# A change to a kernel

A Trainium2 kernel in Tile for eight cores. Each change is traced through the code before it is run; then its result is given, and at the end why.

## The inputs

From the reference program:

~~~python
kernel_name = 'mk_early_fusion_d1_tok_img1024_r4_4a9458'
~~~

The reference program's inputs, by name, type and shape, before any split over the cores:

~~~text
x: bfloat16 [64, 3, 64, 64]
txt: bfloat16 [64, 128, 256]
L0_tok_W: bfloat16 [256, 768]
L0_tok_b: bfloat16 [256]
L0_tok_pos_emb: bfloat16 [16, 256]
L0_attn_qkv_w: bfloat16 [768, 256]
L0_attn_qkv_b: bfloat16 [768]
L0_attn_fc_w: bfloat16 [256, 256]
L0_attn_fc_b: bfloat16 [256]
L0_ffn_w_ln1: bfloat16 [256]
L0_ffn_Wq: bfloat16 [256, 1024]
L0_ffn_Wkva: bfloat16 [256, 64]
L0_ffn_Wkvb: bfloat16 [32, 512]
L0_ffn_Wo: bfloat16 [1024, 256]
L0_ffn_w_ln2: bfloat16 [256]
L0_ffn_Wgate: bfloat16 [256, 8]
L0_ffn_expert_bias: bfloat16 [8]
L0_ffn_Wg: bfloat16 [8, 256, 128]
L0_ffn_Wu: bfloat16 [8, 256, 128]
L0_ffn_Wd: bfloat16 [8, 128, 256]
L0_ffn_sWg: bfloat16 [1, 256, 128]
L0_ffn_sWu: bfloat16 [1, 256, 128]
L0_ffn_sWd: bfloat16 [1, 128, 256]
~~~

## The kernel

This version passes the check below. Parts that the changes do not touch are left out, as marked.

~~~python
import numpy as np
from concourse import mybir
F32 = mybir.dt.float32
F16 = mybir.dt.float16
BF16 = mybir.dt.bfloat16
ALU = mybir.AluOpType
ACT = mybir.ActivationFunctionType
AX = mybir.AxisListType
NB = 8
T = 144
N = NB * T
NT = 9
EPS = 1e-5
GB = 2
NG = NB // GB
W = GB * T
NEG = -60000.0
def input_shard_spec():
    c = ("core_a", "core_b", "hbm")
    return {"x": (c, None, None, None), "txt": (c, None, None)}
def _consts():
    p = np.arange(128)
    parts16, off16, o = [], {}, 0
    def add(name, a):
        nonlocal o
        a = np.asarray(a, np.float32).reshape(128, -1)
        off16[name] = (o, a.shape[1])
        parts16.append(a)
        o += a.shape[1]
    add("ident", np.eye(128))
    e2 = np.zeros((128, 4, 128))
    for j in range(4):
        for t in range(4):
            e2[32 * j + 4 * t + j, t, :] = 1
    add("e2", e2)
    eimg = np.zeros((128, 2, 128))
    sel = np.zeros((128, 2, 128))
    for g in range(2):
        for c in range(128):
            eimg[g * 8 + c // 16, g, c] = 1
            for r in range(4):
                sel[c, g, 32 * r + g * 8 + c // 16] = 1
    e2c = e2.copy()
    for j in range(4):
        for c in (1, 2, 3):
            e2c[32 * j + 15 + c, :, 32 * c : 32 * c + 32] = 1
    add("e2c", e2c)
    add("m4c", np.stack([np.where(p < 32 * c, NEG, 0) for c in (1, 2, 3)], 1))
    b3 = np.zeros((128, 128))
    r3 = np.zeros((128, T))
    for j in range(4):
        for c in (1, 2, 3):
# ... lines 53 to 89 left out
def kernel(tc, ins, outs):
# ... lines 91 to 95 left out
    mm = nc.tensor.matmul
    V, S, G = nc.vector, nc.scalar, nc.gpsimd
    with (
        tc.sbuf_pool(name="const", bufs=1) as cp,
        tc.sbuf_pool(name="big", bufs=1) as bp,
        tc.sbuf_pool(name="work", bufs=2) as wp,
        tc.sbuf_pool(name="ppool", bufs=4) as ppool,
        tc.sbuf_pool(name="gp", bufs=2) as gp,
        tc.psum_pool(name="ps", bufs=2) as ps,
    ):
        S.preload_act_table_set("natural_log_exp_and_others")
        def dma(eng, o_, i_):
            eng.dma_start(out=o_, in_=i_)
        early = bp.tile([128, 8192], BF16, name="early", tag="early")
# ... lines 110 to 112 left out
        c32 = cp.tile([128, c32np.shape[1]], F32, name="c32")
        c16 = cp.tile([128, c16np.shape[1]], F16, name="c16")
        hb = bp.tile([128, NB, 256], BF16, name="hb", tag="hb")
        stg = bp.tile([128, 6144], BF16, name="stg", tag="STG")
# ... lines 117 to 119 left out
        rows = cp.tile([128, 1800], BF16, name="rows")
        pose = cp.tile([128, 256], BF16, name="pose")
# ... lines 122 to 135 left out
        RO = {}
# ... lines 137 to 144 left out
        wkva = cp.tile([128, 2, 64], BF16, name="wkva")
        dma(nc.sync, wkva[:], ins["L0_ffn_Wkva"].rearrange("(a p) d -> p a d", p=128))
        wkvb = cp.tile([64, 512], BF16, name="wkvb")
        for r in range(2):
            dma(nc.sync, wkvb[32 * r : 32 * r + 32, :], ins["L0_ffn_Wkvb"][:, :])
        wo = cp.tile([128, 4, 256], BF16, name="wo")
# ... lines 151 to 153 left out
        wgate = cp.tile([128, 2, 8], BF16, name="wgate")
        dma(nc.sync, wgate[:], ins["L0_ffn_Wgate"].rearrange("(a p) d -> p a d", p=128))
        wg = cp.tile([128, 9, 2, 128], BF16, name="wg")
        wu = cp.tile([128, 9, 2, 128], BF16, name="wu")
        wd = cp.tile([128, 9, 256], BF16, name="wd")
# ... lines 159 to 164 left out
        def C(name):
            o, w = off16[name]
            return c16[:, o : o + w]
        ident32 = c32[:, 0:128]
        cosT, sinT = c32[:, 128:272], c32[:, 272:416]
        mlo = c32[:, 416:417]
        ident16 = C("ident")
        bm8 = C("bm8").rearrange("p (h d) -> p h d", d=32)
        bm8g = bm8.unsqueeze(1)
        identb = cp.tile([128, 128], BF16, name="identb")
        V.tensor_copy(out=identb[:], in_=ident32)
        def pmm(shape=None, dt=F32):
            return ps.tile(shape or [128, 512], dt, name="pm", tag="mm")
        def evac(eng, o_, i_):
            if eng == "s":
                S.copy(out=o_, in_=i_)
            else:
                V.tensor_copy(out=o_, in_=i_)
        for k in range(6):
            (V if k % 2 else G).tensor_copy(
                out=xs2[:, k],
                in_=xs[:, k // 2, (k % 2) * 512 : (k % 2) * 512 + 512].rearrange("q (p n w) -> q n p w", p=8, n=4),
            )
        PT = bp.tile([128, 6, 32, 4], BF16, name="PT")
        tokT = bp.tile([128, 6, 256], BF16, name="tokT", tag="tokT")
# ... lines 190 to 193 left out
        for k in range(6):
            evac("v" if k % 2 else "s", PT[:, k].rearrange("p m n -> p n m"), pt[:, k])
        for half in range(2):
            pt = pmm([128, 3, 256], BF16)
            for k in range(3):
                for a in range(2):
                    kk = half * 3 + k
                    nc.tensor.transpose(out=pt[:, k, a * 128 : a * 128 + 128], in_=tokw[:, a, kk * 128 : kk * 128 + 128], identity=identb[:])
            evac("s" if half else "v", tokT[:, half * 3 : half * 3 + 3], pt[:])
        pimg = pmm([128, 256])
        mm(out=pimg[:], lhsT=C("selpos"), rhs=pose[:], start=True, stop=False)
        mm(out=pimg[:], lhsT=C("r0"), rhs=RO["L0_tok_b"], start=False, stop=False)
        for k in range(6):
            mm(out=pimg[:], lhsT=PT[:, k].rearrange("p m n -> p (m n)"), rhs=tokT[:, k, :], start=False, stop=(k == 5))
        h = bp.tile([128, NT, 256], F32, name="h")
        evac("v", h[:, 0], pimg[:])
        wQ = cp.tile([128, 2, 16, 2, 16], BF16, name="wQ")
        wK = cp.tile([128, 2, 16, 2, 16], BF16, name="wK")
        wV = cp.tile([128, 2, 16, 16], BF16, name="wV")
# ... lines 213 to 221 left out
        bQK = cp.tile([128, 2, 16, 2, 16], BF16, name="bQK")
        bV = cp.tile([128, 16, 16], BF16, name="bV")
# ... lines 224 to 236 left out
        cols = cp.tile([128, 16], F32, name="cols")
        evac("v", cols[:, 0:12], pcol[:, 0:12])
        V.tensor_scalar(out=cols[:, 12:16], in0=cols[:, 4:8], scalar1=mlo, scalar2=None, op0=ALU.mult)
        stat = bp.tile([128, NT, 6], F32, name="stat")
        mv1 = bp.tile([128, NT, 2], F32, name="mv1")
        rs1 = bp.tile([128, NT], F32, name="rs1")
        mvg = bp.tile([128, 2, NG, 3, 2], F32, name="mvg")
        V.memset(mvg[:], 1.0)
        xn = bp.tile([128, NT, 256], F32, name="xn")
        xTh = bp.tile([128, 2, N], F16, name="xTh")
        xTl = bp.tile([128, 2, N], F16, name="xTl")
        xrT = xTh
        xmT = xTl[:].rearrange("p k (g n) -> p k g n", g=NG)
        OT = bp.tile([128, 4, N], F16, name="OT")
        nh6 = cp.tile([128, 6], F32, name="nh6")
        V.memset(nh6[:], -0.5)
        def stats(o_, src, q, i):
            V.bn_stats(out=stat[q, i], in_=src)
            V.bn_aggr(out=o_, in_=stat[q, i])
        def ln1_stats(*idx):
            for i in idx:
                stats(mv1[:, i], h[:, 0] if i == 0 else hb[:, i - 1], slice(0, 128), i)
            n_ = len(idx)
            sl = slice(idx[0], idx[0] + n_)
            tv = wp.tile([128, 3], F32, name="tv", tag="tv")
            V.tensor_scalar(out=tv[:, 0:n_], in0=mv1[:, sl, 1], scalar1=EPS, scalar2=None, op0=ALU.add)
            G.tensor_tensor(out=rs1[:, sl], in0=tv[:, 0:n_], in1=nh6[:, 0:n_], op=ALU.pow)
        def ln1_apply(*idx):
            for i in idx:
                src = h[:, 0] if i == 0 else hb[:, i - 1]
                V.tensor_scalar(out=xn[:, i], in0=src, scalar1=mv1[:, i, 0:1], scalar2=rs1[:, i : i + 1], op0=ALU.subtract, op1=ALU.mult)
        def ln1_T(*idx):
# ... lines 269 to 274 left out
            for k in range(2):
                if idx == (0,):
                    hi, lo = (x_[:, k, :, 0:16] for x_ in xv)
                    src = pt[:, k, 0].rearrange("p (b n) -> p b n", n=16)
                else:
                    hi, lo = (x_[:, k, idx[0] - 1 : idx[0] + 1, 16:T] for x_ in xv)
                    src = pt[:, k]
                S.copy(out=hi, in_=src)
                V.tensor_tensor(out=lo, in0=src, in1=hi, op=ALU.subtract)
            for i in idx:
                src = h[:, 0] if i == 0 else hb[:, i - 1]
                G.tensor_tensor(out=h[:, i], in0=src, in1=xn[:, i], op=ALU.add)
        def ln1(g):
            idx = (1 + 2 * g, 2 + 2 * g)
            ln1_stats(*idx)
            yield
            ln1_apply(*idx)
            yield
            ln1_T(*idx)
            yield
        OTi = {}
        def image_cols(key, g):
            oi = gp.tile([128, 4, GB, 16], F16, name="OTi", tag="OTi", bufs=2)
            G.tensor_copy(out=oi[:], in_=OT[:, :, g * W : g * W + W].rearrange("p t (b n) -> p t b n", n=T)[:, :, :, 0:16])
            OTi[key] = oi
        def pieces(g):
            for bi in range(GB):
                yield bi, slice(0, 128), 1 + GB * g + bi
            yield 2, slice(32 * g, 32 * g + 32), 0
        def outproj(g, key, w_, bias, dst, prev, z):
            pf = pmm([128, 2, 256])
            for bi in range(GB):
                c0 = (GB * g + bi) * T + 16
                for t in range(4):
                    mm(out=pf[:, bi], lhsT=OT[:, t, c0 : c0 + 128], rhs=w_[:, t], start=(t == 0), stop=(t == 3 and bias is None))
                if bias is not None:
                    mm(out=pf[:, bi], lhsT=C("r0"), rhs=bias, start=False, stop=True)
            ti = slice(1 + GB * g, 1 + GB * g + GB)
# ... lines 313 to 315 left out
            for t in range(4):
                mm(out=pi[q], lhsT=OTi[key][:, t].rearrange("p b n -> p (b n)"), rhs=w_[:, t], start=(t == 0), stop=(t == 3 and bias is None))
            if bias is not None:
                mm(out=pi[q], lhsT=C("r0")[:, 0:32], rhs=bias, start=False, stop=True)
            V.tensor_tensor(out=dst[q, 0], in0=pi[q], in1=prev[q, 0], op=ALU.add)
            for s_, q_, i in pieces(g):
                stats(mvg[q_, z, g, s_], dst[q_, i], q_, i)
        def fc(g):
            outproj(g, (1, g), fcT, RO["L0_attn_fc_b"], h, h, 0)
            yield
            tv = wp.tile([128, 2, 3], F32, name="tv2", tag="tv2")
# ... lines 327 to 329 left out
            rg = wp.tile([128, 2, 3], F32, name="rg", tag="rg")
            G.tensor_tensor(out=rg[:].rearrange("p a b -> p (a b)"), in0=tv[:].rearrange("p a b -> p (a b)"), in1=nh6[:], op=ALU.pow)
            yield
            xr = wp.tile([128, 3, 256], F32, name="xr", tag="xr")
# ... lines 334 to 348 left out
        lg = bp.tile([128, NG, 3, 8], F32, name="lg")
        V.memset(lg[:], 0.0)
        comb = cp.tile([128, NG, 3, 128], F16, name="comb")
        combT = bp.tile([128, N], F16, name="combT", tag="tokT")
        obi = bp.tile([128, 256], BF16, name="obi")
        def wo_gate(g):
            outproj(g, (2, g), wo, None, xn, xn, 1)
            yield
            tv = wp.tile([128, 3], F32, name="tv", tag="tv")
            mu, v_ = mvg[:, 1, g, :, 0], mvg[:, 1, g, :, 1]
            V.tensor_tensor(out=tv[:], in0=mu, in1=mu, op=ALU.mult)
            V.scalar_tensor_tensor(out=tv[:], in0=tv[:], scalar=EPS, in1=v_, op0=ALU.add, op1=ALU.add)
            rg = wp.tile([128, 3], F32, name="rg1", tag="rg1")
            G.tensor_tensor(out=rg[:], in0=tv[:], in1=nh6[:, 0:3], op=ALU.pow)
            yield
            xm = wp.tile([128, 3, 256], F32, name="xm", tag="xr")
            for s_, q, i in pieces(g):
                V.tensor_scalar(out=xm[q, s_], in0=xn[q, i], scalar1=rg[q, s_ : s_ + 1], scalar2=None, op0=ALU.mult)
            for s_, q, i in pieces(g):
                G.tensor_tensor(out=h[q, i], in0=h[q, i], in1=xn[q, i], op=ALU.add)
            yield
            q = slice(32 * g, 32 * g + 32)
            for k in range(2):
                kc = slice(k * 128, k * 128 + 128)
                pt = pmm([128, W])
                for bi in range(GB):
                    nc.tensor.transpose(out=pt[:, bi * 128 : bi * 128 + 128], in_=xm[:, bi, kc], identity=ident32)
                nc.tensor.transpose(out=pt[:, 256:288], in_=xm[q, 2, kc], identity=ident32[q, q])
                S.activation(out=xmT[:, k, g], in_=pt[:], func=ACT.Copy, bias=0.0, scale=cols[:, 10 + k : 11 + k])
            yield
            pg = pmm([128, 3, 8])
            for s_, q_, i in pieces(g):
                n_ = q_.stop - q_.start
                for k in range(2):
                    mm(out=pg[q_, s_], lhsT=xmT[:, k, g, s_ * 128 : s_ * 128 + n_], rhs=wgate[:, k], start=(k == 0), stop=False)
                mm(out=pg[q_, s_], lhsT=C("r0")[:, 0:n_], rhs=RO["L0_ffn_expert_bias"], start=False, stop=True)
            V.tensor_copy(out=lg[:, g, 0:2], in_=pg[:, 0:2])
            V.tensor_copy(out=lg[q, g, 2], in_=pg[q, 2])
            yield
            l3 = lg[:, g]
            m1 = wp.tile([128, 3], F32, name="m1", tag="m1")
            m2 = wp.tile([128, 3], F32, name="m2", tag="m2")
            eq = wp.tile([128, 3, 8], F32, name="eq", tag="eq")
            l2 = wp.tile([128, 3, 8], F32, name="l2", tag="l2")
            bc = lambda a: a[:].unsqueeze(2).to_broadcast([128, 3, 8])
            V.tensor_reduce(out=m1[:], in_=l3, axis=AX.X, op=ALU.max)
            V.tensor_tensor(out=eq[:], in0=l3, in1=bc(m1), op=ALU.is_ge)
            V.scalar_tensor_tensor(out=l2[:], in0=eq[:], scalar=-1e30, in1=l3, op0=ALU.mult, op1=ALU.add)
            V.tensor_reduce(out=m2[:], in_=l2[:], axis=AX.X, op=ALU.max)
            V.tensor_tensor(out=eq[:], in0=l3, in1=bc(m2), op=ALU.is_ge)
            V.tensor_tensor(out=l2[:], in0=l3, in1=bc(m1), op=ALU.subtract)
            S.activation(out=l2[:], in_=l2[:], func=ACT.Exp)
            yield
            V.tensor_tensor(out=l2[:], in0=l2[:], in1=eq[:], op=ALU.mult)
            V.tensor_reduce(out=m2[:], in_=l2[:], axis=AX.X, op=ALU.add)
            V.reciprocal(out=m2[:], in_=m2[:])
            V.tensor_tensor(out=comb[:, g, :, 0:8], in0=l2[:], in1=bc(m2), op=ALU.mult)
            yield
            yield
            pc = pmm([128, W])
            for bi in range(GB):
                mm(out=pc[:, bi * 128 : bi * 128 + 128], lhsT=comb[:, g, bi], rhs=ident16, start=True, stop=True)
            mm(out=pc[:, 256:288], lhsT=comb[q, g, 2], rhs=ident16[q, q], start=True, stop=True)
            S.copy(out=combT[:, g * W : g * W + W], in_=pc[:])
            yield
        mbuf = []
        def moe(g):
            if not mbuf:
                mbuf.append(bp.tile([128, 2, 9, W], F16, name="hh", tag="STG"))
                mbuf.append(bp.tile([128, 2, 8, 512], BF16, name="every_all", tag="early"))
            hh, ev = (m_[:, g % 2] for m_ in mbuf)
            for e in range(9):
                pg = ps.tile([128, 2, 512], F32, name="pg", tag="S")
                for z, w in enumerate((wg, wu)):
                    for k in range(2):
                        mm(out=pg[:, z, 0:W], lhsT=w[:, e, k], rhs=xmT[:, k, g], start=(k == 0), stop=(k == 1))
                sg = wp.tile([128, W], F16, name="sg", tag="sg", bufs=3)
                S.activation(out=sg[:], in_=pg[:, 0, 0:W], func=ACT.Silu)
                if e < 8:
                    pc = pmm()
                    mm(out=pc[:, 0:W], lhsT=C("e8")[:, e * 128 : e * 128 + 128], rhs=combT[:, g * W : g * W + W], start=True, stop=True)
                    sc = wp.tile([128, W], F16, name="sc", tag="sc", bufs=3)
                    V.tensor_tensor(out=sc[:], in0=pc[:, 0:W], in1=sg[:], op=ALU.mult)
                else:
                    sc = sg
                V.tensor_tensor(out=hh[:, e], in0=pg[:, 1, 0:W], in1=sc[:], op=ALU.mult)
                yield
            py = ps.tile([128, 2, 256], F32, name="py", tag="po", bufs=1)
            pyi = ps.tile([128, 256], F32, name="pyi", tag="pz", bufs=1)
            q = slice(32 * g, 32 * g + 32)
            for bi in range(GB):
                for e in range(9):
                    mm(out=py[:, bi], lhsT=hh[:, e, bi * 128 : bi * 128 + 128], rhs=wd[:, e], start=(e == 0), stop=(e == 8))
            for e in range(9):
                mm(out=pyi[q], lhsT=hh[:, e, 256:288], rhs=wd[:, e], start=(e == 0), stop=(e == 8))
            ob = wp.tile([128, 512], BF16, name="ob", tag="ob", bufs=2)
            V.tensor_tensor(out=ob[:].rearrange("p (b d) -> p b d", b=2), in0=py[:], in1=h[:, 1 + GB * g : 1 + GB * g + GB], op=ALU.add)
            V.tensor_tensor(out=obi[q], in0=pyi[q], in1=h[q, 0], op=ALU.add)
            dst = out.rearrange("(r b) n d -> n r b d", r=8)
            def share(every, mine):
                with tc.collective(replica_groups=[list(range(8))], shared_outs=[every], sems=1) as cc:
                    (recv,) = cc.sems
                    inc = cc.remote_dma_broadcast_einops(every, mine, remote_sem=recv, repeat="R p f -> S p R f")
                    cc.wait_inc(recv, inc, acquire=[every])
            share(ev, ob[:])
            for bi in range(GB):
                (nc.sync, nc.scalar)[bi % 2 if g == NG - 1 else 0].dma_start(out=dst[16:T, :, GB * g + bi, :], in_=ev[:, :, bi * 256 : bi * 256 + 256])
            if g == NG - 1:
                evi = bp.tile([128, 8, 256], BF16, name="evi", tag="hb")
                share(evi[:], obi[:])
                for b in range(NB):
                    (nc.sync, nc.scalar)[b % 2].dma_start(out=dst[0:16, :, b, :], in_=evi[16 * b : 16 * b + 16])
            yield
        M4 = [cp.tile([128, GB, 4, 32], F16, name=f"M4_{i}") for i in range(2)]
        bdb = [cp.tile([128, 3, 4, GB, 4, 16], F16, name=f"bdb{i}") for i in range(3)]
        bdr = [cp.tile([128, 1, GB, 4, 16], F16, name=f"bdr{i}") for i in range(3)]
# ... lines 465 to 471 left out
        def bd(dst, src, nt, nb, eng):
            for j in range(4):
                q = slice(32 * j, 32 * j + 32)
                iv = src[q, 0:nt, 0:W].rearrange("p t (b n) -> p t b n", n=T)[:, :, :, 0:16]
                eng[j % len(eng)].tensor_copy(out=dst[q, 0:nt, :, j, :], in_=iv)
        def block(bi):
            return slice(bi * T, bi * T + T)
        def bn(ap, nb):
            return ap.rearrange("p (b n) -> p b n", b=nb)
        def bcast(ap, p_, n_):
            return ap.unsqueeze(1).to_broadcast([p_, GB, n_])
        nb = GB
        mTs = {}
        def maxima(key, hf, terms, causal):
            mx = wp.tile([128, GB, 8], F32, name="mx", tag="mx")
            mxd = wp.tile([128, GB, 16], F16, name="mxd", tag="mxd")
            def image():
                kn = 16 if causal else T
                si = pmm()
                if causal:
                    mm(out=si[:, 0 : nb * 16], lhsT=ident16, rhs=bcast(C("dSi"), 128, 16), start=True, stop=False, skip_group_check=True)
                for bi in range(nb):
                    for tt in range(2):
                        t = 2 * hf + tt
                        for ti, (Q, Qb, K, Kb, ksh) in enumerate(terms):
                            mm(
                                out=si[64 * tt : 64 * tt + 64, bi * kn : bi * kn + kn],
                                lhsT=Qb[:, t, bi].rearrange("p a c -> p (a c)"),
                                rhs=K[:, 0 if ksh else t, bi * T : bi * T + kn],
                                start=(ti == 0 and not causal),
                                stop=(ti == len(terms) - 1),
                                skip_group_check=True,
                            )
                mxi = wp.tile([128, GB], F32, name="mxi", tag="mxi")
                V.tensor_reduce(out=mxi[:], in_=bn(si[:, 0 : nb * kn], nb), axis=AX.X, op=ALU.max)
                V.scalar_tensor_tensor(
                    out=mxd[:],
                    in0=mxi[:].unsqueeze(2).to_broadcast([128, nb, 16]),
                    scalar=-1.0,
                    in1=bcast(C("msk16"), 128, 16),
                    op0=ALU.mult,
                    op1=ALU.mult,
                )
            for k_ in range(4):
                tt, half = divmod(k_, 2)
                t = 2 * hf + tt
                st = ps.tile([128, 2, 512], F32, name="st", tag="S")
                if causal:
                    for jj in range(2):
                        q = slice(32 * (half * 2 + jj), 32 * (half * 2 + jj) + 32)
                        mm(
                            out=bn(st[:, jj, 0:W], nb)[:, :, 48:T],
                            lhsT=C("b3")[q],
                            rhs=bcast(C("r3")[q, 48:T], 32, T - 48),
                            start=True,
                            stop=False,
                            skip_group_check=True,
                        )
                    for jj in range(2):
                        for r in range(4):
                            q = slice(32 * r, 32 * r + 32)
                            mm(
                                out=bn(st[q, jj, 0:W], nb)[:, :, 16 + 32 * r : 48 + 32 * r],
                                lhsT=ident16[q, q],
                                rhs=bcast(C("dS")[q], 32, 32),
                                start=False,
                                stop=False,
                                skip_group_check=True,
                            )
                for bi in range(nb):
                    for ti, (Q, Qb, K, Kb, ksh) in enumerate(terms):
                        for jj in range(2):
                            q = slice(32 * (half * 2 + jj), 32 * (half * 2 + jj) + 32)
                            mm(
                                out=st[:, jj, block(bi)],
                                lhsT=Q[q, t, bi * T + 16 : bi * T + T],
                                rhs=K[q, 0 if ksh else t, block(bi)],
                                start=(ti == 0 and not causal),
                                stop=(ti == len(terms) - 1),
                                skip_group_check=True,
                            )
                    if bi < nb - 1:
                        yield
                V.tensor_reduce(
                    out=mx[:, :, 2 * k_ : 2 * k_ + 2].rearrange("p b j -> p j b"),
                    in_=st[:, :, 0:W].rearrange("p j (b n) -> p j b n", n=T),
                    axis=AX.X,
                    op=ALU.max,
                )
                if k_ == 2:
                    image()
                yield
            m4 = M4[hf]
            V.tensor_scalar(
                out=m4[:, :, :, 8 * hf : 8 * hf + 8],
                in0=mx[:].unsqueeze(2).to_broadcast([128, nb, 4, 8]),
                scalar1=-1.0,
                scalar2=None,
                op0=ALU.mult,
            )
            yield
            pm = pmm()
            for bi in range(nb):
                mm(out=pm[:, bi * T + 16 : bi * T + T], lhsT=m4[:, bi].rearrange("p a c -> p (a c)"), rhs=ident16, start=True, stop=True)
            mm(out=bn(pm[:, 0:W], nb)[:, :, 0:16], lhsT=C("sel")[:, hf * 128 : hf * 128 + 128], rhs=mxd[:], start=True, stop=True)
            mT = wp.tile([128, W], F16, name="mT", tag="mT")
            S.copy(out=mT[:], in_=pm[:, 0:W])
            mTs[key, hf] = mT
            yield
        def probs(key, hf, terms, Vt, Vi, scale, causal):
            c0 = key[1] * W
            mT = mTs[key, hf]
            n0 = 16 if causal else 0
            n = T - n0
            Wt = nb * n
            Pi = ppool.tile([128, W], F16, name="Pi", tag="Pi", bufs=2)
            si = pmm()
            mm(out=si[:, 0:W], lhsT=C("eimg")[:, hf * 128 : hf * 128 + 128], rhs=mT[:], start=True, stop=False, skip_group_check=True)
            if causal:
                mm(out=bn(si[:, 0:W], nb)[:, :, 0:16], lhsT=ident16, rhs=bcast(C("dTi"), 128, 16), start=False, stop=False, skip_group_check=True)
            for bi in range(nb):
                for tt in range(2):
                    t = 2 * hf + tt
                    for ti, (Q, Qb, K, Kb, ksh) in enumerate(terms):
                        mm(
                            out=si[64 * tt : 64 * tt + 64, block(bi)],
                            lhsT=Kb[:, 0 if ksh else t, bi].rearrange("p a c -> p (a c)"),
                            rhs=Q[:, t, block(bi)],
                            start=False,
                            stop=(ti == len(terms) - 1),
                            skip_group_check=True,
                        )
            S.activation(out=Pi[:], in_=si[:, 0:W], func=ACT.Exp, scale=scale)
            Ps = {}
            def pv(tt):
                t = 2 * hf + tt
                po = ps.tile([128, 512], F32, name="po", tag="po", bufs=1)
                pz = ps.tile([128, 512], F32, name="pz", tag="pz", bufs=1)
                hb_ = tt * 4
                for bi in range(nb):
                    for src in range(2):
                        for dst in (1, 0):
                            for j in range(4):
                                q = slice(32 * j, 32 * j + 32)
                                if src == 0:
                                    rhs = Ps[tt, j // 2][:, j % 2, bi * n : bi * n + n]
                                    lw = (Vt[:, bi, t * 4 + j, :], C("ones"))[dst]
                                    cs = slice(bi * T + n0, bi * T + T)
                                else:
                                    rhs = Pi[:, block(bi)]
                                    lw = (Vi[:, bi, t * 4 + j, :], C("bm8")[:, (hb_ + j) * 32 : (hb_ + j) * 32 + 32])[dst]
                                    cs = block(bi)
                                mm(out=(po, pz)[dst][q, cs], lhsT=lw, rhs=rhs, start=(src == 0), stop=(src == 1), skip_group_check=True)
                zs = wp.tile([128, W], F32, name="zs", tag="f1")
                S.activation(out=zs[:], in_=pz[:, 0:W], func=ACT.Ln)
                S.activation(out=zs[:], in_=zs[:], func=ACT.Exp, scale=-1.0)
                V.tensor_tensor(out=OT[:, t, c0 : c0 + W], in0=po[:, 0:W], in1=zs[:], op=ALU.mult)
            for k_ in range(4):
                tt, half = divmod(k_, 2)
                t = 2 * hf + tt
                st = ps.tile([128, 2, 512], F32, name="st", tag="S")
                for jj in range(2):
                    q = slice(32 * (half * 2 + jj), 32 * (half * 2 + jj) + 32)
                    mm(
                        out=st[:, jj, 0:Wt],
                        lhsT=C("e2c" if causal else "e2")[q, t * 128 : t * 128 + 128],
                        rhs=bn(mT[q, :], nb)[:, :, n0:T],
                        start=True,
                        stop=False,
                        skip_group_check=True,
                    )
                for bi in range(nb):
                    for ti, (Q, Qb, K, Kb, ksh) in enumerate(terms):
                        for jj in range(2):
                            q = slice(32 * (half * 2 + jj), 32 * (half * 2 + jj) + 32)
                            mm(
                                out=st[:, jj, bi * n : bi * n + n],
                                lhsT=K[q, 0 if ksh else t, bi * T + 16 : bi * T + T],
                                rhs=Q[q, t, bi * T + n0 : bi * T + T],
                                start=False,
                                stop=(ti == len(terms) - 1 and not causal),
                                skip_group_check=True,
                            )
                    if bi < nb - 1:
                        yield
                if causal:
                    for jj in range(2):
                        for r in range(4):
                            q = slice(32 * r, 32 * r + 32)
                            mm(
                                out=bn(st[q, jj, 0:Wt], nb)[:, :, 32 * r : 32 * r + 32],
                                lhsT=ident16[q, q],
                                rhs=bcast(C("dT")[q], 32, 32),
                                start=False,
                                stop=True,
                                skip_group_check=True,
                            )
                P = ppool.tile([128, 2, W], F16, name="P", tag="P")
                S.activation(out=P[:, :, 0:Wt], in_=st[:, :, 0:Wt], func=ACT.Exp, scale=scale)
                Ps[tt, half] = P
                if k_ == 2:
                    pv(0)
                yield
            yield
            pv(1)
            if hf == 1:
                image_cols(key, key[1])
            yield
        ab = {}
        def gtile(name, shape, bufs=3):
            return gp.tile(shape, F16, name=name, tag=name, bufs=bufs)
        def qkv1(gi):
            bb = bdb[gi % 3]
            b0, nb = GB * gi, GB
            cs = slice(b0 * T, b0 * T + W)
            QH, QL, K2 = (gtile(n_, [128, 4, W]) for n_ in ("gA", "gB", "gC"))
            for t in range(4):
                for wt, z in ((wQ, 0), (wK, 1)):
                    pq = pmm()
                    for k in range(2):
                        lw = wt[:, k, 4 * t : 4 * t + 4].rearrange("p a b c -> p (a b c)")
                        mm(out=pq[:, 0:W], lhsT=lw, rhs=xTh[:, k, cs], start=(k == 0), stop=False)
                        mm(out=pq[:, 0:W], lhsT=lw, rhs=xTl[:, k, cs], start=False, stop=(k == 1))
                    if z == 0:
                        S.activation(out=QH[:, t, 0:W], in_=pq[:, 0:W], func=ACT.Identity, bias=cols[:, t : t + 1], scale=1.0)
                        V.scalar_tensor_tensor(out=QL[:, t, 0:W], in0=pq[:, 0:W], scalar=cols[:, t : t + 1], in1=QH[:, t, 0:W], op0=ALU.add, op1=ALU.subtract)
                    else:
                        hm = wp.tile([128, W], F16, name="hm", tag="hm")
                        S.activation(out=hm[:, 0:W], in_=pq[:, 0:W], func=ACT.Identity, bias=cols[:, 12 + t : 13 + t], scale=mlo)
                        V.scalar_tensor_tensor(out=K2[:, t, 0:W], in0=pq[:, 0:W], scalar=cols[:, 4 + t : 5 + t], in1=hm[:, 0:W], op0=ALU.add, op1=ALU.subtract)
                    yield
            Vt, Vi = (gtile(n_, [128, GB, 16, 32]) for n_ in ("gVt", "gVi"))
            ximg = gtile("ximg", [128, 2, 2, 128], 2)
            vimg = gtile("vimg", [128, 16, 2, 16], 2)
            for q_, xT in enumerate((xTh, xTl)):
                iv = xT[:, :, cs].rearrange("p k (b n) -> p k b n", n=T)[:, :, :, 0:16]
                G.tensor_copy(out=ximg[:, q_, :, 0 : nb * 16].rearrange("p k (b n) -> p k b n", n=16), in_=iv)
            def vproj(pv, lw, np_):
                for k in range(2):
                    for q_ in range(2):
                        mm(out=pv, lhsT=lw(q_, k), rhs=wV[:, k], start=(k == 0 and q_ == 0), stop=False)
                mm(out=pv, lhsT=C("r0")[:, 0:np_], rhs=bV[:], start=False, stop=True)
            np_ = nb * 16
            pvi = pmm([128, 16, 16])
            vproj(pvi[0:np_], lambda q_, k: ximg[:, q_, k, 0:np_], np_)
            S.copy(out=vimg[0:np_, :, 0], in_=pvi[0:np_])
            V.tensor_tensor(out=vimg[0:np_, :, 1], in0=pvi[0:np_], in1=vimg[0:np_, :, 0], op=ALU.subtract)
            for bi in range(nb):
                pv = pmm([128, 16, 16])
                vproj(pv[:], lambda q_, k: (xTh, xTl)[q_][:, k, (b0 + bi) * T + 16 : (b0 + bi) * T + T], 128)
                S.copy(out=Vt[:, bi, :, 0:16], in_=pv[:])
                V.tensor_tensor(out=Vt[:, bi, :, 16:32], in0=pv[:], in1=Vt[:, bi, :, 0:16], op=ALU.subtract)
                pr = pmm()
                mm(out=pr[:], lhsT=C("rep")[0:np_, bi * 128 : bi * 128 + 128], rhs=vimg[0:np_].rearrange("p h a d -> p (h a d)"), start=True, stop=True)
                V.tensor_tensor(
                    out=Vi[:, bi].rearrange("p (g h) d -> p g (h d)", g=2),
                    in0=pr[:].rearrange("p (g c) -> p g c", g=2),
                    in1=C("bm8").unsqueeze(1).to_broadcast([128, 2, 256]),
                    op=ALU.mult,
                )
                yield
            for z, src in enumerate((QH, QL, K2)):
                bd(bb[:, z], src, 4, nb, (V, G))
            ab[1, gi] = ([(QH, bb[:, 0], K2, bb[:, 2], False), (QL, bb[:, 1], K2, bb[:, 2], False)], Vt, Vi)
            yield
        def proj2(gi):
            bb, br = bdb[(NG + gi) % 3], bdr[(NG + gi) % 3]
            b0, nb = GB * gi, GB
            cs = slice(b0 * T, b0 * T + W)
            QN, QR, KN = (gtile(n_, [128, 4, W]) for n_ in ("gA", "gB", "gC"))
            KR = gtile("gD", [128, 1, W])
            Vt, Vi = (gtile(n_, [128, GB, 16, 32]) for n_ in ("gVt", "gVi"))
            lat = gtile("lat", [64, W], 2)
            lrep = gtile("lrep", [64, GB, 8, 16], 2)
            cb = cosT.unsqueeze(1).to_broadcast([128, nb, T])
            sb = sinT.unsqueeze(1).to_broadcast([128, nb, T])
            def proj(po_, w):
                for k in range(2):
                    mm(out=po_, lhsT=w(k), rhs=xrT[:, k, cs], start=(k == 0), stop=(k == 1))
            def rope(dst, wa, ws):
                pa = pmm()
                proj(pa[:, 0:W], wa)
                ra = wp.tile([128, GB, T], F32, name="ra", tag="f1")
                V.tensor_tensor(out=ra[:, 0:nb], in0=pa[:, 0:W].rearrange("p (b n) -> p b n", n=T), in1=cb, op=ALU.mult)
                pb = pmm()
                proj(pb[:, 0:W], ws)
                rb = wp.tile([128, GB, T], F32, name="rb", tag="f2")
                V.tensor_tensor(out=rb[:, 0:nb], in0=pb[:, 0:W].rearrange("p (b n) -> p b n", n=T), in1=sb, op=ALU.mult)
                G.tensor_tensor(out=dst, in0=ra[:, 0:nb].rearrange("p b n -> p (b n)"), in1=rb[:, 0:nb].rearrange("p b n -> p (b n)"), op=ALU.add)
            pl = pmm()
            proj(pl[0:64, 0:W], lambda k: wkL[:, k].rearrange("p a c -> p (a c)"))
            S.copy(out=lat[:, 0:W], in_=pl[0:64, 0:W])
            V.tensor_tensor(out=lat[32:64, 0:W], in0=pl[32:64, 0:W], in1=lat[32:64, 0:W], op=ALU.subtract)
            lv_ = lat[:, 0:W].rearrange("p (b n) -> p b n", n=T)[:, :, 0:16]
            G.tensor_copy(out=lrep[:, 0:nb], in_=lv_.unsqueeze(2).to_broadcast([64, nb, 8, 16]))
            rope(KR[:, 0, 0:W], lambda k: wkR[:, k].rearrange("p a c -> p (a c)"), lambda k: wkS[:, k].rearrange("p a b c -> p (a b c)"))
            bd(br, KR, 1, nb, (G, V))
            yield
            for t in range(4):
                pk = pmm()
                mm(out=pk[:, 0:W], lhsT=wkvb[:, t * 128 : t * 128 + 128], rhs=lat[:, 0:W], start=True, stop=True)
                S.copy(out=KN[:, t, 0:W], in_=pk[:, 0:W])
                pq = pmm()
                proj(pq[:, 0:W], lambda k: wqN[:, k, 4 * t : 4 * t + 4].rearrange("p a c -> p (a c)"))
                S.copy(out=QN[:, t, 0:W], in_=pq[:, 0:W])
                rope(QR[:, t, 0:W], lambda k: wqR[:, k, 4 * t : 4 * t + 4].rearrange("p a c -> p (a c)"), lambda k: wqS[:, k, 4 * t : 4 * t + 4].rearrange("p a b c -> p (a b c)"))
                yield
            for bi in range(nb):
                pv = pmm()
                mm(out=pv[:], lhsT=lat[:, bi * T + 16 : bi * T + T], rhs=wkvb[:], start=True, stop=True)
                S.copy(out=Vt[:, bi], in_=pv[:].rearrange("p (h d) -> p h d", d=32))
                pv2 = pmm()
                mm(out=pv2[:], lhsT=lrep[:, bi].rearrange("p a c -> p (a c)"), rhs=wkvb[:], start=True, stop=True)
                V.tensor_tensor(
                    out=Vi[:, bi].rearrange("p (g h) d -> p g (h d)", g=2),
                    in0=pv2[:].rearrange("p (g c) -> p g c", g=2),
                    in1=C("bm8").unsqueeze(1).to_broadcast([128, 2, 256]),
                    op=ALU.mult,
                )
                yield
            for z, src in enumerate((QN, QR, KN)):
                bd(bb[:, z], src, 4, nb, (V, G))
            ab[2, gi] = ([(QN, bb[:, 0], KN, bb[:, 2], False), (QR, bb[:, 1], KR, br, True)], Vt, Vi)
            yield
        def drain(*gens):
            gens = list(gens)
            while gens:
                for g_ in list(gens):
                    if next(g_, gens) is gens:
                        gens.remove(g_)
        units = [(a, g, hf) for a in (1, 2) for g in range(NG) for hf in range(2)]
        def mgen(n):
            a, g, hf = units[n]
            if hf == 0:
                finish((qkv1, proj2)[a - 1], g)
            yield from maxima((a, g), hf, ab[a, g][0], a == 2)
        def pgen(n):
            a, g, hf = units[n]
            terms, Vt, Vi = ab[a, g]
            yield from probs((a, g), hf, terms, Vt, Vi, (0.25, 0.125)[a - 1], a == 2)
        aux = {}
        def finish(fn, g):
            drain(aux.pop((fn, g), iter(())))
        def once(fn, *args):
            fn(*args)
            yield
        fcDD = cp.tile([128, 2, 16, 2, 16], BF16, name="fcDD")
        wqN = cp.tile([128, 2, 16, 32], BF16, name="wqN")
        wqR = cp.tile([128, 2, 16, 32], BF16, name="wqR")
        wqS = cp.tile([128, 2, 16, 16, 2], BF16, name="wqS")
        wkL = cp.tile([128, 2, 2, 32], BF16, name="wkL")
        wkR = cp.tile([128, 2, 4, 32], BF16, name="wkR")
        wkS = cp.tile([128, 2, 4, 16, 2], BF16, name="wkS")
        fcT = cp.tile([128, 4, 256], BF16, name="fcT")
        def late_weights():
            G.memset(comb[:], 0.0)
            for dup in range(2):
                for a in range(2):
                    G.tensor_copy(out=fcDD[:, a, :, dup, :], in_=fcw[:, a].rearrange("p (h d) -> p h d", d=16))
            for k in range(2):
                hv = wq[:, k].rearrange("p (h e) -> p h e", e=64)
                G.tensor_copy(out=wqN[:, k], in_=hv[:, :, 0:32])
                G.tensor_copy(out=wqR[:, k], in_=hv[:, :, 32:64])
                pr = hv[:, :, 32:64].rearrange("p h (i two) -> p h i two", two=2)
                G.tensor_scalar(out=wqS[:, k, :, :, 0], in0=pr[:, :, :, 1], scalar1=-1.0, scalar2=None, op0=ALU.mult)
                G.tensor_copy(out=wqS[:, k, :, :, 1], in_=pr[:, :, :, 0])
                kl = wkva[:, k, 0:32].unsqueeze(1)
                kp = wkva[:, k, 32:64].rearrange("p (i two) -> p i two", two=2).unsqueeze(1)
                G.tensor_copy(out=wkL[:, k], in_=kl.to_broadcast([128, 2, 32]))
                G.tensor_copy(out=wkR[:, k], in_=wkva[:, k, 32:64].unsqueeze(1).to_broadcast([128, 4, 32]))
                G.tensor_scalar(out=wkS[:, k, :, :, 0], in0=kp[:, :, :, 1].to_broadcast([128, 4, 16]), scalar1=-1.0, scalar2=None, op0=ALU.mult)
                G.tensor_copy(out=wkS[:, k, :, :, 1], in_=kp[:, :, :, 0].to_broadcast([128, 4, 16]))
            yield
        def fct_():
            pt = pmm([128, 4, 256], BF16)
            for t in range(4):
                for a in range(2):
                    nc.tensor.transpose(out=pt[:, t, a * 128 : a * 128 + 128], in_=fcDD[:, a, 4 * t : 4 * t + 4].rearrange("p a b c -> p (a b c)"), identity=identb[:])
            evac("v", fcT[:], pt[:])
            yield
        starts = {
            0: [(ln1, 1, 1), (qkv1, 1, 2)],
            5: [(ln1, 2, 1)],
            8: [(qkv1, 2, 2)],
            10: [(ln1, 3, 1)],
            14: [(fc, 0, 1), (qkv1, 3, 2)],
            22: [(fc, 1, 1), (proj2, 0, 2)],
            30: [(fc, 2, 1), (proj2, 1, 2)],
            38: [(fc, 3, 1), (proj2, 2, 2)],
            46: [(wo_gate, 0, 1), (proj2, 3, 2)],
            54: [(wo_gate, 1, 1)],
            62: [(wo_gate, 2, 1)],
        }
        moes = {58: 0}
        E_ = mybir.EngineType
        with tc.manual_schedule(engines={E_.PE, E_.Activation}):
            ln1_stats(1, 2)
            ln1_apply(1, 2)
            ln1_T(1, 2)
            ln1_stats(0)
            ln1_apply(0)
            ln1_T(0)
            drain(qkv1(0))
            late = []
            core = []
            for step in range(70):
                if step < 64 and step % 4 == 0:
                    core.append(mgen(step // 4))
                if step >= 5 and (step - 5) % 4 == 0 and (step - 5) // 4 < 16:
                    core.append(pgen((step - 5) // 4))
                for fn, g, rate in starts.get(step, ()):
                    if fn is qkv1:
                        finish(ln1, g)
                    if fn is proj2:
                        finish(fc, g)
                    aux[fn, g] = fn(g)
                    late.append(((fn, g), rate))
                if step == 2:
                    drain(late_weights())
                if step == 8:
                    drain(fct_())
                if step in moes:
                    finish(wo_gate, moes[step])
                    drain(moe(moes[step]))
                for sub in range(2):
                    for g_ in list(core):
                        if next(g_, core) is core:
                            core.remove(g_)
                for key, rate in late:
                    if key in aux:
                        for _ in range(rate):
                            if next(aux[key], aux) is aux:
                                del aux[key]
                                break
            drain(*core)
            finish(wo_gate, 1)
            drain(wo_gate(3), moe(1), aux.pop((wo_gate, 2), iter(())))
            drain(moe(2))
            drain(moe(3))
~~~

## The check

Each version is built for the chip and then run in the instruction-level simulator with its race detector on. The run must end, and the outputs must be finite and agree with the reference within bounds. A version can fail by a data race, a semaphore race, a deadlock, NaN or inf, wrong values, a read of memory that it has not written, or a refusal by the build. The simulator fills memory that was never written with NaN and refuses most reads of bytes that still belong to an earlier tile. Tile gives a tile its slot at its first write; tiles of one tag take their slots in the order in which the code first writes them, while other ready work may be reordered; a deadlock over slots is found when the kernel is built. The race detector takes semaphore waits and drains, with what follows from them, as order. Queue order serves between TensorE's matmuls and transposes, except in the row-tile case below; on another engine it does not order a compute instruction's write after an earlier compute instruction's read, whatever the distance. It also counts as data races, when nothing orders them, two engines on one PSUM bank and 32-partition quadrant, reads included; two matmuls from different row tiles of one tiling mode into one bank and quadrant; and two Pool instructions in which different Q7 cores both read or both write the same 16 partitions, the cores being counted from each operand's start partition. A wait on an engine's compute instruction covers its earlier compute instructions. Most reads of SBUF or PSUM bytes last written under another tensor's name are refused, padding included.

## Change 1, to the kernel above

~~~diff
--- before.py
+++ after.py
@@ -12,6 +12,7 @@
 NT = 9
 EPS = 1e-5
 GB = 2
+WARM = 1
 NG = NB // GB
 W = GB * T
 NEG = -60000.0
@@ -558,6 +559,7 @@
                     axis=AX.X,
                     op=ALU.max,
                 )
+                yield
                 if k_ == 2:
                     image()
                 yield
@@ -577,6 +579,7 @@
             mT = wp.tile([128, W], F16, name="mT", tag="mT")
             S.copy(out=mT[:], in_=pm[:, 0:W])
             mTs[key, hf] = mT
+            yield
             yield
         def probs(key, hf, terms, Vt, Vi, scale, causal):
             c0 = key[1] * W
@@ -603,10 +606,15 @@
                         )
             S.activation(out=Pi[:], in_=si[:, 0:W], func=ACT.Exp, scale=scale)
             Ps = {}
+            pzs = []
+            def warm():
+                if not pzs:
+                    pzs.append(ps.tile([128, 512], F32, name="pz", tag="pz", bufs=1))
+                mm(out=pzs[0][:], lhsT=ident16, rhs=C("e2"), start=True, stop=True, skip_group_check=True)
             def pv(tt):
                 t = 2 * hf + tt
                 po = ps.tile([128, 512], F32, name="po", tag="po", bufs=1)
-                pz = ps.tile([128, 512], F32, name="pz", tag="pz", bufs=1)
+                pz = pzs.pop() if pzs else ps.tile([128, 512], F32, name="pz", tag="pz", bufs=1)
                 hb_ = tt * 4
                 for bi in range(nb):
                     for src in range(2):
@@ -629,6 +637,9 @@
             for k_ in range(4):
                 tt, half = divmod(k_, 2)
                 t = 2 * hf + tt
+                if k_ != 2:
+                    for _ in range(WARM):
+                        warm()
                 st = ps.tile([128, 2, 512], F32, name="st", tag="S")
                 for jj in range(2):
                     q = slice(32 * (half * 2 + jj), 32 * (half * 2 + jj) + 32)
@@ -669,9 +680,11 @@
                 P = ppool.tile([128, 2, W], F16, name="P", tag="P")
                 S.activation(out=P[:, :, 0:Wt], in_=st[:, :, 0:Wt], func=ACT.Exp, scale=scale)
                 Ps[tt, half] = P
+                yield
                 if k_ == 2:
                     pv(0)
                 yield
+            yield
             yield
             pv(1)
             if hf == 1:
@@ -716,11 +729,13 @@
             vproj(pvi[0:np_], lambda q_, k: ximg[:, q_, k, 0:np_], np_)
             S.copy(out=vimg[0:np_, :, 0], in_=pvi[0:np_])
             V.tensor_tensor(out=vimg[0:np_, :, 1], in0=pvi[0:np_], in1=vimg[0:np_, :, 0], op=ALU.subtract)
+            yield
             for bi in range(nb):
                 pv = pmm([128, 16, 16])
                 vproj(pv[:], lambda q_, k: (xTh, xTl)[q_][:, k, (b0 + bi) * T + 16 : (b0 + bi) * T + T], 128)
                 S.copy(out=Vt[:, bi, :, 0:16], in_=pv[:])
                 V.tensor_tensor(out=Vt[:, bi, :, 16:32], in0=pv[:], in1=Vt[:, bi, :, 0:16], op=ALU.subtract)
+                yield
                 pr = pmm()
                 mm(out=pr[:], lhsT=C("rep")[0:np_, bi * 128 : bi * 128 + 128], rhs=vimg[0:np_].rearrange("p h a d -> p (h a d)"), start=True, stop=True)
                 V.tensor_tensor(
@@ -753,6 +768,7 @@
                 proj(pa[:, 0:W], wa)
                 ra = wp.tile([128, GB, T], F32, name="ra", tag="f1")
                 V.tensor_tensor(out=ra[:, 0:nb], in0=pa[:, 0:W].rearrange("p (b n) -> p b n", n=T), in1=cb, op=ALU.mult)
+                yield
                 pb = pmm()
                 proj(pb[:, 0:W], ws)
                 rb = wp.tile([128, GB, T], F32, name="rb", tag="f2")
@@ -764,22 +780,26 @@
             V.tensor_tensor(out=lat[32:64, 0:W], in0=pl[32:64, 0:W], in1=lat[32:64, 0:W], op=ALU.subtract)
             lv_ = lat[:, 0:W].rearrange("p (b n) -> p b n", n=T)[:, :, 0:16]
             G.tensor_copy(out=lrep[:, 0:nb], in_=lv_.unsqueeze(2).to_broadcast([64, nb, 8, 16]))
-            rope(KR[:, 0, 0:W], lambda k: wkR[:, k].rearrange("p a c -> p (a c)"), lambda k: wkS[:, k].rearrange("p a b c -> p (a b c)"))
+            yield
+            yield from rope(KR[:, 0, 0:W], lambda k: wkR[:, k].rearrange("p a c -> p (a c)"), lambda k: wkS[:, k].rearrange("p a b c -> p (a b c)"))
             bd(br, KR, 1, nb, (G, V))
             yield
             for t in range(4):
                 pk = pmm()
                 mm(out=pk[:, 0:W], lhsT=wkvb[:, t * 128 : t * 128 + 128], rhs=lat[:, 0:W], start=True, stop=True)
                 S.copy(out=KN[:, t, 0:W], in_=pk[:, 0:W])
+                yield
                 pq = pmm()
                 proj(pq[:, 0:W], lambda k: wqN[:, k, 4 * t : 4 * t + 4].rearrange("p a c -> p (a c)"))
                 S.copy(out=QN[:, t, 0:W], in_=pq[:, 0:W])
-                rope(QR[:, t, 0:W], lambda k: wqR[:, k, 4 * t : 4 * t + 4].rearrange("p a c -> p (a c)"), lambda k: wqS[:, k, 4 * t : 4 * t + 4].rearrange("p a b c -> p (a b c)"))
+                yield
+                yield from rope(QR[:, t, 0:W], lambda k: wqR[:, k, 4 * t : 4 * t + 4].rearrange("p a c -> p (a c)"), lambda k: wqS[:, k, 4 * t : 4 * t + 4].rearrange("p a b c -> p (a b c)"))
                 yield
             for bi in range(nb):
                 pv = pmm()
                 mm(out=pv[:], lhsT=lat[:, bi * T + 16 : bi * T + T], rhs=wkvb[:], start=True, stop=True)
                 S.copy(out=Vt[:, bi], in_=pv[:].rearrange("p (h d) -> p h d", d=32))
+                yield
                 pv2 = pmm()
                 mm(out=pv2[:], lhsT=lrep[:, bi].rearrange("p a c -> p (a c)"), rhs=wkvb[:], start=True, stop=True)
                 V.tensor_tensor(
@@ -854,13 +874,18 @@
             5: [(ln1, 2, 1)],
             8: [(qkv1, 2, 2)],
             10: [(ln1, 3, 1)],
-            14: [(fc, 0, 1), (qkv1, 3, 2)],
-            22: [(fc, 1, 1), (proj2, 0, 2)],
-            30: [(fc, 2, 1), (proj2, 1, 2)],
-            38: [(fc, 3, 1), (proj2, 2, 2)],
-            46: [(wo_gate, 0, 1), (proj2, 3, 2)],
-            54: [(wo_gate, 1, 1)],
-            62: [(wo_gate, 2, 1)],
+            14: [(qkv1, 3, 2)],
+            15: [(fc, 0, 1)],
+            22: [(proj2, 0, 4)],
+            23: [(fc, 1, 1)],
+            30: [(proj2, 1, 4)],
+            31: [(fc, 2, 1)],
+            38: [(proj2, 2, 4)],
+            39: [(fc, 3, 1)],
+            46: [(proj2, 3, 4)],
+            47: [(wo_gate, 0, 1)],
+            55: [(wo_gate, 1, 1)],
+            63: [(wo_gate, 2, 1)],
         }
         moes = {58: 0}
         E_ = mybir.EngineType
@@ -893,16 +918,15 @@
                 if step in moes:
                     finish(wo_gate, moes[step])
                     drain(moe(moes[step]))
-                for sub in range(2):
+                for sub in range(3):
                     for g_ in list(core):
                         if next(g_, core) is core:
                             core.remove(g_)
-                for key, rate in late:
-                    if key in aux:
-                        for _ in range(rate):
-                            if next(aux[key], aux) is aux:
-                                del aux[key]
-                                break
+                    if sub:
+                        for key, rate in late:
+                            for _ in range((rate + 2 - sub) // 2):
+                                if key in aux and next(aux[key], aux) is aux:
+                                    del aux[key]
             drain(*core)
             finish(wo_gate, 1)
             drain(wo_gate(3), moe(1), aux.pop((wo_gate, 2), iter(())))
~~~

### Trace

1. Hunks in order.
- `WARM = 1`: a constant only.
- `maxima`: one more `yield` after each row maximum, and one more after `mTs[key, hf] = mT`.
- `probs`: `warm()` allocates a PSUM tile `pz` (tag `pz`, `bufs=1`), keeps it in the per-call list `pzs` and writes it by a matmul. `pv` pops that tile.
- The k loop of `probs` calls `warm()` for `k_` 0, 1 and 3, gains a `yield` after `Ps[tt, half] = P`, and there is one more `yield` before `pv(1)`.
- `qkv1`: yields between the projections.
- `proj2`: `rope` becomes a generator with `yield from`, plus further yields. Tags `f1`, `f2` and `mm` are touched.
- `starts`: `fc` and `wo_gate` move one step later, `proj2` gets rate 4.
- Driver: three subs per step; late work runs after subs 1 and 2.

2. Is the warm matmul a legal instruction? `mm(out=pzs[0][:], lhsT=ident16, rhs=C("e2"), ...)` has a 128x128 F16 stationary operand. `e2` is (128, 4, 128), so 512 columns move and the output is 512 fp32, exactly one 2 KiB bank. Both operands are in `c16`, which earlier matmuls also read. The operation itself is legal. Its data does not matter: `pv` begins each row group with `start=(src == 0)`; that group's later pieces are in the same form as before.

3. When does `maxima` deliver `mT`? With `nb` = 2, each k trip now has three yields: after `bi` 0, after the reduce, and at the end. Nexts 1 to 12 cover the k loop, next 13 writes `m4`, next 14 writes `mT`. Unit n starts at step 4n with three nexts per step, so `mT` exists at step 4n+4, sub 1. `probs` for unit n starts at step 4n+5, so `mTs[key, hf]` is set. `mT` has two slots: unit n's last read is in k trip 3, at step 4n+8, and unit n+2's write is at step 4n+12. This closes.

4. Timetable of `probs` for a unit starting at step s.
- Step s: next 1 runs warm and the first part of k 0, next 2 its Exp, next 3 the end of the trip.
- Step s+1: nexts 4 to 6, k 1; `warm()` finds `pzs` filled and reuses the tile.
- Step s+2: next 7 starts k 2 without warm, next 8 its Exp, next 9 (sub 2) runs `pv(0)`, which pops the tile.
- Step s+3: next 10 starts k 3; `pzs` is empty, so `warm()` allocates a second tile. Nexts 11 and 12 finish the trip.
- Step s+4: nexts 13 and 14 stop at the two added waits, next 15 (sub 2) runs `pv(1)`, which pops the second tile.

5. Do two units overlap on tag `pz`? `(step - 5) % 4 == 0` starts a unit every four steps: 5, 9, 13, up to 65. The unit of step 5 runs `pv(1)` at step 9, sub 2. The unit of step 9 runs its first `warm()` at step 9, sub 0. `pzs = []` is inside `probs`, so the new unit has its own empty list and calls `ps.tile(..., tag="pz", bufs=1)`.

At that point the tile of the old unit, first written at step 8, sub 0, still has `pv(1)`'s matmuls and the `S.activation(out=zs[:], in_=pz[:, 0:W], func=ACT.Ln)` to come. The code order on tag `pz` is: old tile written (step 8), new tile written (step 9, sub 0), old tile written and read again (step 9, sub 2). The single slot cannot serve that order.

6. Could the scheduler move `pv(1)` in front of the new warm matmul? `pv(1)` does not depend on the new tile, so free reordering would solve it. The loop, however, stands under `tc.manual_schedule(engines={E_.PE, E_.Activation})`, which names exactly TensorE and ScalarE and is read here as keeping their code order. Then the warm matmul waits for the release of the old tile, the release waits for `pv(1)`'s matmuls and the Ln, and those matmuls come later on the same TensorE stream. That is a cycle. The Trainium skill page on TensorE lets only LDWEIGHTS be pulled ahead, with matmuls in program order, so the chip's queue does not break it either. Had k trip 3 not warmed, `pv(1)` would want the slot while the new unit's k 0 tile is held until step s+2 of that unit: the same cycle turned round.

7. Was this tag safe before? In the old code `pz` was allocated, filled, and read by the Ln all within one call of `pv`, with no yield inside. No tile of the tag stayed open across another generator's turn. The held list is what removes that property.

8. Does `moe` meet the tag too? At step 58 `drain(moe(0))` writes `pyi`, tag `pz`. The unit of step 57 has a warm tile open from step 57, sub 0, until `pv(0)` at step 59. `pyi`'s matmuls would wait on matmuls after them in TensorE order: a second cycle of the same kind, later.

9. Does the yield in `rope` leave `f1` blocked? `ra` and `zs` share `f1` with two slots. At rate 4, `(4 + 2 - sub) // 2` gives two nexts after sub 1 and two after sub 2. Between `ra` and its reader at most one core pass at sub 2 intervenes. A `pv` falls at sub 2 of every second step, one per pass, so one `zs` stands beside `ra`: two tiles, two slots. Successive `proj2` calls take 24 yields, six steps, and start eight apart, so two never interleave. This closes. `pa` and `pb` are consumed before the next yield, so tag `mm` is not held across one.

10. Is the schedule of the late work still in time? `fc(g)` starts at 15+8g; `image_cols` for (1, g) is issued at step 13+8g, sub 2, so `OTi` exists. `proj2(g)` at 22+8g calls `finish(fc, g)` first. `wo_gate(0)` at 47 follows the (2, 0) unit's end at step 45. `mgen` calls `finish` for its producer. Rate 1 gives one next after sub 1 and none after sub 2; rate 2 gives one after each. Deleting a finished key is guarded by `key in aux`. Nothing fails here.

11. Left-out lines (`_consts` in part, `ln1_T`, `outproj`) do not touch how `probs` holds `pz`.

12. Weighing. The one-slot tag `pz` is first asked for a second tile at step 9 while the first is still to be used by later TensorE work. It follows from fixed trip counts, on every schedule that keeps the named engines in code order. The `moe` conflict at step 58 is behind it. Nothing else found fails earlier. The forecast is a slot deadlock found when the kernel is built; the remaining doubt is how strictly `manual_schedule` holds the order.

Verdict before the run: it deadlocks (chance of passing: 4 in 100).

### Result

The version deadlocked.

~~~text
concourse.bass_interp.DeadlockException: Deadlock detected!
Tile pz_932 (needed by I-933, InstMatmult from kernel.py::613) is waiting for a slot of tag 'pz' (without tag= or offset=, a tile's tag is its name) of pool 'ps' (bufs=1); all of that tag's slots are held by pz_864.
If the tiles on a line above must be live at the same time, raise bufs= for their tag or give some of them another tag.
Core 0, ins I-935, InstMatmult from kernel.py::646 deadlocked waiting for instruction I-933, InstMatmult from kernel.py::613 to start in instruction I-935
Core 0, ins I-936, InstMatmult from kernel.py::646 deadlocked waiting for instruction I-935, InstMatmult from kernel.py::646 to start in instruction I-936
Core 0, ins I-937, InstMatmult from kernel.py::658 deadlocked waiting for instruction I-936, InstMatmult from kernel.py::646 to start in instruction I-937
Core 0, ins I-937, InstMatmult from kernel.py::658 deadlocked waiting for instruction I-935, InstMatmult from kernel.py::646 to start in instruction I-937
Core 0, ins I-938, InstMatmult from kernel.py::658 deadlocked waiting for instruction I-937, InstMatmult from kernel.py::658 to start in instruction I-938
Core 0, ins I-939, InstMatmult from kernel.py::658 deadlocked waiting for instruction I-938, InstMatmult from kernel.py::658 to start in instruction I-939
Core 0, ins I-939, InstMatmult from kernel.py::658 deadlocked waiting for instruction I-935, InstMatmult from kernels/tile_own_5
~~~

## Trying a fix

Steps 5 and 6: `pz_932`, first written by I-933 (`warm()`, line 613), wants the only slot, held by `pz_864`; I-935 (line 646) waits behind I-933, and the text is cut. No `pz` tile may span a yield; eight PSUM banks are taken, so another slot is unavailable.

~~~diff
--- before.py
+++ after.py
@@ -607,13 +607,11 @@
             S.activation(out=Pi[:], in_=si[:, 0:W], func=ACT.Exp, scale=scale)
             Ps = {}
-            pzs = []
             def warm():
-                if not pzs:
-                    pzs.append(ps.tile([128, 512], F32, name="pz", tag="pz", bufs=1))
-                mm(out=pzs[0][:], lhsT=ident16, rhs=C("e2"), start=True, stop=True, skip_group_check=True)
+                pw = ps.tile([128, 512], F32, name="pw", tag="pz", bufs=1)
+                mm(out=pw[:], lhsT=ident16, rhs=C("e2"), start=True, stop=True, skip_group_check=True)
             def pv(tt):
                 t = 2 * hf + tt
                 po = ps.tile([128, 512], F32, name="po", tag="po", bufs=1)
-                pz = pzs.pop() if pzs else ps.tile([128, 512], F32, name="pz", tag="pz", bufs=1)
+                pz = ps.tile([128, 512], F32, name="pz", tag="pz", bufs=1)
                 hb_ = tt * 4
                 for bi in range(nb):
~~~

Each warm tile now ends with its own matmul, and `pv` fills and reads its tile in one call, so every slot request follows the last use of its predecessor, `pyi` included. The bank count is unchanged. Two risks remain: a tile that nothing reads might be refused, and the added yields might hide a second slot fault. Counts for `S`, `f1`, `P`, `Pi`, `mT` and the `g` tags close, so passing is likely. Chance of passing: 87 in 100.

The patched version passed the check.

The run confirms that the version builds and passes with warm matmuls at `k_` 0, 1 and 3; the patched version was not run on a chip. It cures the fault, adds no order beyond turns on the slot, and gives up no warm matmul. The added yields and new `starts` were not tested alone. "No `pz` tile may span a yield" is too strong: one may, if no other tile of the tag is first written before its last use.

## Why change 1 failed

A one-slot tag serves a new tile only after every use of the old one, and under `tc.manual_schedule` with `E_.PE` those uses cannot move ahead of the waiting matmul in TensorE code order. The message names the waiting tile, the holder of the slot and the first matmuls that queue behind; it is cut before any matmul of `pv(1)`, so that the holder's remaining uses stand behind them is read from the code. Before the change, allocation, matmuls and the ScalarE Ln stood inside one call of `pv`, so the next request for the slot always came after them.

On a chip. The build stops while the instructions are being ordered, so no program exists and nothing reaches a chip.

The trace in hindsight. Right cause. Step 5 decided it, with step 4's timetable. Step 4 has one false phrase: "the two added waits"; the diff adds one yield before `pv(1)`, the other stood already. The timing (next 15, sub 2) holds on recount, as do 4n+12, 24 yields and 13+8g. Step 6 left open how strictly `manual_schedule` keeps code order; the message, with its chain of matmuls waiting for one another to start, settles that for TensorE. Step 8's second conflict, `pyi` at step 58 against the tile warmed at step 57, follows from the code in the failing version (not run, since the build stops earlier). The patched version lacks it: the unit of step 57 still warms at `k_` 0, but that tile has no use after its own matmul, so `drain(moe(0))` meets no open tile of the tag.

To carry over. When a change holds a one-slot tile across the yields of interleaved generators under a fixed engine order, tabulate first write and last use for two successive instances turn by turn, and for any other user of the tag such as `pyi`.
